# A change to a kernel

A Trainium2 kernel in Tile. Each change is traced through the code before it is run; then its result is given, and at the end why.

## The inputs

From the reference program:

~~~python
kernel_name = 'mk_gnn_ffn_d1_gnn_r16_0338d9'
~~~

The reference program's inputs, by name, type and shape:

~~~text
x: float32 [625, 768]
src: int32 [20000]
dst: int32 [20000]
L0_gnn_W1: float32 [768, 1024]
L0_gnn_a_src1: float32 [4, 256]
L0_gnn_a_dst1: float32 [4, 256]
L0_gnn_b1: float32 [1024]
L0_gnn_g1: float32 [1024]
L0_gnn_be1: float32 [1024]
L0_gnn_Wr1: float32 [768, 1024]
L0_gnn_br1: float32 [1024]
L0_gnn_W2: float32 [1024, 768]
L0_gnn_a_src2: float32 [1, 768]
L0_gnn_a_dst2: float32 [1, 768]
L0_gnn_b2: float32 [768]
L0_gnn_g2: float32 [768]
L0_gnn_be2: float32 [768]
L0_gnn_Wr2: float32 [1024, 768]
L0_gnn_br2: float32 [768]
L0_ffn_ln1_g: float32 [768]
L0_ffn_ln1_b: float32 [768]
L0_ffn_ln2_g: float32 [768]
L0_ffn_ln2_b: float32 [768]
L0_ffn_Wq: float32 [12, 768, 64]
L0_ffn_Wk: float32 [12, 768, 64]
L0_ffn_Wv: float32 [12, 768, 64]
L0_ffn_Wp: float32 [768, 768]
L0_ffn_bp: float32 [768]
L0_ffn_Wg: float32 [768, 8]
L0_ffn_W1: float32 [8, 768, 3072]
L0_ffn_b1: float32 [8, 3072]
L0_ffn_W2: float32 [8, 3072, 768]
L0_ffn_b2: float32 [8, 768]
~~~

## The kernel

This version passes the check below. Parts that the changes do not touch are left out, as marked.

~~~python
from contextlib import ExitStack
import concourse.bass as bass
import concourse.tile as tile
from concourse import mybir
from concourse.bass import ds
from concourse.masks import make_identity
from concourse._compat import with_exitstack
F32 = mybir.dt.float32
F16 = mybir.dt.float16
BF16 = mybir.dt.bfloat16
I32 = mybir.dt.int32
U32 = mybir.dt.uint32
AF = mybir.ActivationFunctionType
OP = mybir.AluOpType
AX = mybir.AxisListType
PSUM = bass.MemoryType.PSUM
DRAM = bass.MemoryType.DRAM
N = 625
R = 125
T = N // R
D = 768
KD = D // 128
HC = 1024
KH = HC // 128
HEADS, HID = 4, 256
NE = 20000
EJ = NE // R
GJ = 8
G = EJ // GJ
SH = (N + 1) // 2
FIELD = 4096.0
PART = 16
ROUND = 12582912.0
H, HS = 12, 64
# ... lines 35 to 41 stand in the diff
NEG = -1.0e30
EPS = 1e-5
ORDER = mybir.DependencyInfo(mybir.DependencyClass.Sync, mybir.DependencyReason.DATA)
def row_bcast(v, n):
    return bass.AP(tensor=v.tensor, offset=v.offset, ap=[[0, R], [1, n]])
@with_exitstack
def gnn_moe_kernel(ctx: ExitStack, tc: tile.TileContext, p, out):
    nc = tc.nc
    const = ctx.enter_context(tc.tile_pool(name="const", bufs=1))
    keep = ctx.enter_context(tc.tile_pool(name="keep", bufs=1))
    small = ctx.enter_context(tc.tile_pool(name="small", bufs=4))
    dram = ctx.enter_context(tc.tile_pool(name="dram", bufs=1, space=DRAM))
    early = ctx.enter_context(ExitStack())
    wp = early.enter_context(tc.tile_pool(name="wp", bufs=4))
    xg = dram.tile([NR, D], F32, name="xg")
    xr = dram.tile([NR, D + 1], F32, name="xr")
    xid = keep.tile([R, T, D + 1], F32, name="xid")
    x = xid[:, :, :D]
    nc.gpsimd.iota(xid.bitcast(I32)[:, :, D:D + 1].rearrange("p t o -> p (t o)"),
                   pattern=[[R, T]], base=0, channel_multiplier=1)
# ... lines 62 to 69 left out
    ident = const.tile([128, 128], F32, name="ident")
# ... lines 71 to 75 left out
    nc.gpsimd.affine_select(before32, before32, pattern=[[1, R]], compare_op=OP.is_gt, fill=0.0,
                            base=0, channel_multiplier=-1)
    before = const.tile([R, R], BF16, name="before")
    nc.vector.tensor_copy(before, before32)
    ones = const.tile([R, R], BF16, name="ones")
    nc.vector.memset(ones, 1.0)
    idr = ident[:R, :R]
# ... lines 83 to 99 left out
    with tc.tile_pool(name="gnn", bufs=1) as gp:
        C = gp.tile([R, T, N], F32, name="C")
        yT = gp.tile([128, KD, N], F32, name="yT")
        xl = gp.tile([R, T, HC], F32, tag="xl", name="xl1")
        rows = gp.tile([R, HEADS, N], F32, tag="rows", name="rows1")
# ... lines 105 to 109 left out
        with tc.tile_pool(name="oneh", bufs=12) as op_, \
                tc.tile_pool(name="cps", bufs=1, space=PSUM) as cps_, \
                tc.tile_pool(name="pps", bufs=3, space=PSUM) as pps:
# ... lines 113 to 123 left out
            iota = etile([N], "iota", F16)
# ... lines 125 to 128 left out
            dst = etile([G, GJ], "dst")
            nc.vector.tensor_copy(dst, edges[:, 1])
            src = etile([G, GJ], "src")
# ... lines 132 to 136 left out
            past = etile([G, GJ], "past")
# ... lines 138 to 141 left out
            pt0 = pps.tile([128, 512], F32, tag="p1", name="pt0")
# ... lines 143 to 202 left out
                        tp = pps.tile([128, 4, 128], F32, tag="p1", name="tpy")
# ... lines 204 to 209 left out
                        pp = pps.tile([128, 512], F32, tag="p1", name="pp1")
# ... lines 211 to 223 left out
                    tp = pps.tile([128, 4, 128], F32, tag="p1", name="tpa1")
# ... lines 225 to 268 left out
            ptot = pps.tile([128, 512], F32, tag="p1", name="ptot")
# ... lines 270 to 288 left out
        with tc.tile_pool(name="gw", bufs=3) as gw, \
                tc.tile_pool(name="gps", bufs=3, space=PSUM) as ps:
            def turn(dst, src, k, t):
                tp = ps.tile([128, 8, 128], F32, tag="p2", name="tp")
                for i in range(k):
                    nc.tensor.transpose(tp[:, i, :R], src[:, i * 128:(i + 1) * 128], idr)
                nc.scalar.copy(dst[:, :, cols(t)], tp[:, :k, :R])
# ... lines 296 to 311 left out
                            junk = gw.tile([R, HC], F32, tag="hw", name="junk")
# ... lines 313 to 315 left out
                rows = gp.tile([R, HEADS, N], F32, tag="rows", name="rows2")
# ... lines 317 to 352 left out
            w2 = halves("w2", p["L0_gnn_W2"], KH, 384)
# ... lines 354 to 359 left out
            for t in range(T):
                agg, inv = gather_messages(t, HEADS, pieces, xl, rows, al)
                pr = ps.tile([128, 1024], F32, tag="p2", name="pr")
                for i in range(2):
                    for c in range(KD):
                        nc.tensor.matmul(pr[:R, i * 512:(i + 1) * 512], yT[:, c, cols(t)],
                                         wr1[i][:, c, :], start=(c == 0), stop=(c == KD - 1))
                hw = gw.tile([R, HC], F32, tag="hw", name="hw1")
                for h in range(HEADS):
                    c = slice(h * HID, (h + 1) * HID)
                    nc.vector.scalar_tensor_tensor(hw[:, c], agg[:R, c], inv[:, h:h + 1], b1[:, c],
                                                   op0=OP.mult, op1=OP.add)
                norm_affine(hw, hw, HC, g1, be1)
# ... lines 373 to 385 stand in the diff
            rows, al = alphas(xl, 1, D, p["L0_gnn_a_src2"], p["L0_gnn_a_dst2"])
            b2 = load_bc("bc2", p["L0_gnn_b2"], D)
            g2 = load_bc("bc3", p["L0_gnn_g2"], D)
            be2 = load_bc("bc0", p["L0_gnn_be2"], D)
            br2 = load_bc("bc1", p["L0_gnn_br2"], D)
            pieces = [[(0, 0, 384), (512, 384, 384)]]
            for t in range(T):
                agg, inv = gather_messages(t, 1, pieces, xl, rows, al)
                pr = ps.tile([128, 2, 512], F32, tag="p2", name="pr2")
# ... lines 395 to 398 left out
                hw = gw.tile([R, HC], F32, tag="hw", name="hw2")
                for i in range(2):
                    c = slice(i * 384, (i + 1) * 384)
                    nc.vector.scalar_tensor_tensor(hw[:, c], agg[:R, i * 512:i * 512 + 384],
                                                   inv[:, 0:1], b2[:, c], op0=OP.mult, op1=OP.add)
                norm_affine(hw[:, :D], hw[:, :D], D, g2, be2)
                nc.vector.tensor_add(x[:, t, :], x[:, t, :], hw[:, :D])
                nc.vector.tensor_add(x[:, t, :], x[:, t, :], br2)
                xv = x[:, t, :].rearrange("p (i c) -> p i c", i=2)
                nc.vector.tensor_add(xv, xv, pr[:R, :, :384])
    pos = [keep.tile([R, 1], I32, name=f"pos{t}") for t in range(T)]
    nblk = keep.tile([1, 1], I32, name="nblk")
# ... lines 411 to 432 stand in the diff
            nc.gpsimd.dma_start(bb, p["L0_ffn_b1"][i * E // 2:(i + 1) * E // 2, :]
                                .rearrange("e (k p) -> (e k) p", p=128))
            tb = ps.tile([128, 512], F32, tag="tp", name="tb")
            nc.tensor.transpose(tb[:, :half], bb, ident[:half, :half])
            nc.vector.tensor_copy(bT_all[:, i * E // 2:(i + 1) * E // 2, :],
                                  tb[:, :half].rearrange("p (e k) -> p e k", k=NK))
        def head_weights(name, w, which=(0, 1)):
            got = []
            for i in which:
                t_ = wp.tile([128, 3072], F32, tag="w", name=f"{name}{i}")
                v_ = t_[:, :KD * 384].rearrange("p (k n) -> p k n", k=KD)
# ... lines 444 to 449 left out
        def turn(dst, src, k, t):
            for a in range(0, k, 3):
                tp = ps.tile([128, 512], F32, tag="tp", name="tp")
                for i in range(3):
                    nc.tensor.transpose(tp[:, i * R:(i + 1) * R],
                                        src[:, (a + i) * 128:(a + i + 1) * 128], idr)
                nc.scalar.copy(dst[:, a:a + 3, cols(t)],
                               tp[:, :3 * R].rearrange("p (k t) -> p k t", k=3))
        xx = ap.tile([R, T, D], F32, name="xx")
        hT = ap.tile([128, KD, N], F32, tag="xT", name="hT")
        for t in range(T):
            mu, rs = norm_stats(x[:, t, :], D)
            nc.vector.tensor_scalar(xx[:, t, :], x[:, t, :], mu, rs, op0=OP.subtract, op1=OP.mult)
            hw = aw.tile([R, 2, N], F32, tag="e", name="h", bufs=2)
            hw = hw.rearrange("p h n -> p (h n)")[:, :D]
# ... lines 465 to 468 left out
        nc.gpsimd.affine_select(later, later, pattern=[[-1, N]], compare_op=OP.is_ge, fill=NEG,
                                base=(T - 1) * R, channel_multiplier=1)
        v = a1.tile([R, T, D], F32, name="v")
        w = head_weights("L0_ffn_Wv", p["L0_ffn_Wv"])
        for t in range(T):
            for i in range(2):
                pp = ps.tile([128, 512], F32, tag="p1", name="pv")
                for c in range(KD):
                    nc.tensor.matmul(pp[:R, :384], hT[:, c, cols(t)], w[i][:, c, :],
                                     start=(c == 0), stop=(c == KD - 1))
                (nc.scalar.copy if i else nc.vector.tensor_copy)(v[:, t, i * 384:(i + 1) * 384],
                                                                 pp[:R, :384])
        wq, wk = [], []
# ... lines 482 to 492 stand in the diff
        qk = {}
        def queries_keys(j):
            i, c0 = j // 3, (j % 3) * 128
            qk[j] = [aw.tile([128, N], F32, name=n, bufs=2) for n in ("qT", "kT")]
            for dst, w, scale in ((qk[j][0], wq[i], D ** -0.5), (qk[j][1], wk[i], 1.0)):
                for a, b in ((0, SH), (SH, N)):
                    pp = ps.tile([128, 512], F32, tag="p1", name="pq")
                    for c in range(KD):
                        nc.tensor.matmul(pp[:, :b - a], w[:, c, c0:c0 + 128], hT[:, c, a:b],
# ... lines 502 to 505 left out
        def weigh(j, t):
            n = (t + 1) * R
            if n <= 512:
                both = ps.tile([128, 2, 512], F32, tag="sc", name="sc")
                sc = [both[:R, h, :n] for h in range(2)]
            else:
                sc = [ps.tile([128, 1024], F32, tag="sc", name="sc")[:R, :n] for h in range(2)]
# ... lines 513 to 528 left out
            rd = aw.tile([R, 2, HS], F32, name="rd")
# ... lines 530 to 533 left out
            eT = aw.tile([128, 2, T, R], F32, tag="eT", name="eT", bufs=2)[:R]
            blocks = [(h, u) for h in range(2) for u in range(t + 1)]
            for k in range(0, len(blocks), 4):
                tp = ps.tile([128, 512], F32, tag="tp", name="tpe")
# ... lines 538 to 549 left out
        def mix(j, t):
            eT, rd = state.pop((j, t))
            o = ps.tile([128, 512], F32, tag="p1", name="o")
            for u in range(t + 1):
                for h in range(2):
                    c = (2 * j + h) * HS
                    nc.tensor.matmul(o[h * HS:(h + 1) * HS, :R], v[:, u, c:c + HS], eT[:, h, u, :],
                                     start=(u == 0), stop=(u == t))
            rb = ps.tile([128, 512], F32, tag="tp", name="rdT")
            nc.tensor.transpose(rb[:, :R], rd.rearrange("p h s -> p (h s)"), idr)
# ... lines 560 to 568 stand in the diff
                    nc.tensor.transpose(tp[:, i * R:(i + 1) * R],
                                        src[:, (k + i) * 128:(k + i + 1) * 128], idr)
                nc.scalar.copy(dst[:, k:k + 3, :], tp[:, :3 * R].rearrange("p (k t) -> p k t", k=3))
            return dst
        def finish(t):
            pp = ps.tile([128, 2, 512], F32, tag="sc", name="po")
            for i in range(2):
                for c in range(KD):
                    nc.tensor.matmul(pp[:R, i, :384], aT[:, c, cols(t)], wpj[i][:, c, :],
# ... lines 578 to 618 stand in the diff
            nc.vector.tensor_scalar(ohr[:, t, :], io8, rot[:, 0:1], rot[:, 1:2], op0=OP.subtract,
                                    op1=OP.is_equal)
        for _ in queries_keys(0):
            pass
        units = [(j, t) for j in range(H // 2) for t in range(T)]
        ahead = iter(())
        for i in range(len(units) + 2):
            if i < len(units):
                j, t = units[i]
                if t == 0:
                    for _ in ahead:
                        pass
                    ahead = queries_keys(j + 1) if j + 1 < H // 2 else iter(())
                weigh(j, t)
                next(ahead, None)
            if 1 <= i <= len(units):
# ... lines 635 to 902 stand in the diff
    'L0_gnn_b2', 'L0_gnn_g2', 'L0_gnn_be2', 'L0_gnn_Wr2', 'L0_gnn_br2', 'L0_ffn_ln1_g',
    'L0_ffn_ln1_b', 'L0_ffn_ln2_g', 'L0_ffn_ln2_b', 'L0_ffn_Wq', 'L0_ffn_Wk', 'L0_ffn_Wv',
    'L0_ffn_Wp', 'L0_ffn_bp', 'L0_ffn_Wg', 'L0_ffn_W1', 'L0_ffn_b1', 'L0_ffn_W2', 'L0_ffn_b2',
]
def kernel(**inputs):
    import numpy as _np
    import concourse.bacc as _bacc
# ... lines 910 to 914 left out
    for name in _INS:
        a = _np.ascontiguousarray(inputs[name])
        arrays[f"in_{name}_dram"] = a
        args[name] = nc.dram_tensor(f"in_{name}_dram", a.shape, _mybir.dt.from_np(a.dtype),
                                    kind="ExternalInput").ap()
# ... lines 920 to 924 left out
~~~

## The check

Each version is built for the chip and then run in the instruction-level simulator with its race detector on. The run must end, and the outputs must be finite and agree with the reference within bounds. A version can fail by a data race, a semaphore race, a deadlock, NaN or inf, wrong values, a read of memory that it has not written, or a refusal by the build. The simulator fills memory that was never written with NaN and refuses most reads of bytes that still belong to an earlier tile. Tile gives a tile its slot at its first write; tiles of one tag take their slots in the order in which the code first writes them, while other ready work may be reordered; a deadlock over slots is found when the kernel is built.

## Change 1, to the kernel above

~~~diff
--- before.py
+++ after.py
@@ -35,7 +35,8 @@
 E, DF = 8, 3072
 B = 128
 NS = E * 2 + N // B
-NR = 1024
+RE = 640
+NR = E * RE + B
 FC = 1024
 NFC = DF // FC
 NK = DF // 128
@@ -373,13 +374,6 @@
                 nc.vector.scalar_tensor_tensor(hw, hw, 0.0, pr[:R, :], op0=OP.max, op1=OP.add)
                 nc.vector.tensor_add(hw, hw, br1)
                 turn(h1T, hw, KH, t)
-            zt = gw.tile([128, HC], F32, tag="hw", name="zt")
-            nc.vector.memset(zt[:, :D], 0.0)
-            nc.gpsimd.iota(zt.bitcast(I32)[:, D:D + 1], pattern=[[0, 1]], base=N,
-                           channel_multiplier=0)
-            for buf, w in ((xg, D), (xr, D + 1)):
-                nc.gpsimd.dma_start(buf.rearrange("(b p) d -> p b d", p=B),
-                                    zt[:, None, :w].to_broadcast([128, buf.shape[0] // B, w]))
             wr2 = halves("wr2", p["L0_gnn_Wr2"], KH, 384)
             xl = gp.tile([R, T, HC], F32, tag="xl", name="xl2")
             project(h1T, KH, w2, 384, xl)
@@ -411,22 +405,23 @@
     table = keep.tile([1, 4, NS + 1], I32, name="table")
     first = keep.tile([1, 1], I32, name="first")
     bT_all = keep.tile([128, E, NK], F32, name="bT_all")
-    with tc.tile_pool(name="att", bufs=1) as a1, \
-            tc.tile_pool(name="aw", bufs=3) as aw, \
-            tc.tile_pool(name="rt", bufs=1) as ap, \
-            tc.tile_pool(name="aps", bufs=2, space=PSUM) as ps:
+    sx = ctx.enter_context(tc.tile_pool(name="sx", bufs=1, side="right"))
+    rt = ctx.enter_context(ExitStack())
+    ap = rt.enter_context(tc.tile_pool(name="rt", bufs=1, side="right"))
+    with tc.tile_pool(name="att", bufs=1) as a1, tc.tile_pool(name="aw", bufs=3) as aw,             tc.tile_pool(name="aps", bufs=2, space=PSUM) as ps:
         def load_v(b, v):
             nc.gpsimd.dma_start(b, row_bcast(v, D))
             return b
         l1 = a1.tile([R, 2, D], F32, tag="aT", name="l1")
         l1g = load_v(l1[:, 0, :], p["L0_ffn_ln1_g"])
         l1b = load_v(l1[:, 1, :], p["L0_ffn_ln1_b"])
-        bp, l2g, l2b = (load_v(ap.tile([R, D], F32, name=n), p["L0_ffn_" + m])
+        bp, l2g, l2b = (load_v(ap.tile([B, D], F32, tag=n, name=n)[:R], p["L0_ffn_" + m])
                         for n, m in (("bp", "bp"), ("l2g", "ln2_g"), ("l2b", "ln2_b")))
         wg = ap.tile([128, KD, E], F32, name="wg")
         nc.gpsimd.dma_start(wg, p["L0_ffn_Wg"].rearrange("(k p) e -> p k e", p=128))
-        b2e = ap.tile([E, D], F32, name="b2e")
-        nc.gpsimd.dma_start(b2e, p["L0_ffn_b2"])
+        zt = ap.tile([B, D + 1], F32, tag="zt", name="zt")
+        nc.vector.memset(zt[:, :D], 0.0)
+        nc.gpsimd.iota(zt.bitcast(I32)[:, D:D + 1], pattern=[[0, 1]], base=N, channel_multiplier=0)
         half = E * NK // 2
         for i in range(2):
             bb = aw.tile([half, 128], F32, name="bb", bufs=2)
@@ -482,11 +477,19 @@
         for i in range(2):
             wq.append(head_weights("L0_ffn_Wq", p["L0_ffn_Wq"], (i,))[0])
             wk.append(head_weights("L0_ffn_Wk", p["L0_ffn_Wk"], (i,))[0])
+        sp_order = ExitStack()
+        sp_order.enter_context(tc.manual_schedule(engines={mybir.EngineType.SP}))
         wpj = []
         for i in range(2):
             wpj.append(a1.tile([128, KD, 384], F32, name=f"wpj{i}"))
             nc.sync.dma_start(wpj[i], p["L0_ffn_Wp"][:, i * 384:(i + 1) * 384]
                               .rearrange("(k p) n -> p k n", p=128))
+        nb = NR // B
+        for buf, w in ((xg, D), (xr, D + 1)):
+            v_ = buf.rearrange("(p b) d -> p b d", b=nb)
+            for b in range(0, nb, 8):
+                n = min(8, nb - b)
+                nc.sync.dma_start(v_[:, b:b + n, :], zt[:, None, :w].to_broadcast([B, n, w]))
         h2 = ap.tile([R, T, D], F32, tag="xT", name="h2")
         lg = ap.tile([R, T, E], F32, name="lg")
         aT = a1.tile([128, KD, N], F32, tag="aT", name="aT")
@@ -560,9 +563,7 @@
             rdT = aw.tile([128, R], F32, name="rdT", bufs=2)
             nc.scalar.copy(rdT, rb[:, :R])
             nc.vector.tensor_mul(aT[:, j, cols(t)], o[:, :R], rdT)
-        def tile_turned(src, name):
-            dst = aw.tile([128, 2, T, R], F32, tag="eT", name=name, bufs=2)
-            dst = dst.rearrange("p h u t -> p (h u) t")[:, :KD, :]
+        def tile_turned(src, dst):
             for k in range(0, KD, 3):
                 tp = ps.tile([128, 512], F32, tag="tp", name="tp")
                 for i in range(3):
@@ -578,41 +579,65 @@
                                      start=(c == 0), stop=(c == KD - 1))
             xv = xx[:, t, :].rearrange("p (i c) -> p i c", i=2)
             nc.vector.tensor_add(xv, xv, pp[:R, :, :384])
-            nc.vector.tensor_add(xx[:, t, :], xx[:, t, :], bp)
             norm_affine(h2[:, t, :], xx[:, t, :], D, l2g, l2b)
         def gate(t):
-            h2T = tile_turned(h2[:, t, :], "h2T")
+            if t < T - 1:
+                h2T = aw.tile([128, 2, T, R], F32, tag="eT", name="h2T", bufs=2)
+                h2T = h2T.rearrange("p h u t -> p (h u) t")[:, :KD, :]
+            else:
+                h2T = ap.tile([128, KD, R], F32, name="h2T")
+            tile_turned(h2[:, t, :], h2T)
             pl = ps.tile([128, 512], F32, tag="p1", name="pl")
             for c in range(KD):
                 nc.tensor.matmul(pl[:R, :E], h2T[:, c, :], wg[:, c, :],
                                  start=(c == 0), stop=(c == KD - 1))
             nc.vector.tensor_copy(lg[:, t, :], pl[:R, :E])
         ef = ap.tile([R, T], F32, name="ef")
-        oh = ap.tile([R, T, E], F32, name="oh")
+        oh = ap.tile([R, T, E], BF16, name="oh")
         ohr = ap.tile([R, T, E], BF16, name="ohr")
         io8 = ap.tile([R, E], F32, name="io8")
         nc.gpsimd.iota(io8, pattern=[[1, E]], base=0, channel_multiplier=0,
                        allow_small_or_imprecise_dtypes=True)
-        down8 = ap.tile([R, E], F32, name="down8")
-        nc.gpsimd.iota(down8, pattern=[[-1, E]], base=E, channel_multiplier=0,
-                       allow_small_or_imprecise_dtypes=True)
         origin = ap.tile([R, 1], F32, name="origin")
+        def best(a):
+            mx = small.tile([R, 8], F32, name="mx")
+            nc.vector.max(mx, a)
+            mi = small.tile([R, 8], U32, name="mi")
+            nc.vector.max_index(mi, mx, a)
+            return mi[:, 0:1]
         def choose(t):
-            mx = small.tile([R, 8], F32, name="mx")
-            nc.vector.max(mx, lg[:, t, :])
-            mi = small.tile([R, 8], U32, name="mi")
-            nc.vector.max_index(mi, mx, lg[:, t, :])
-            nc.vector.tensor_copy(ef[:, t:t + 1], mi[:, 0:1])
+            nc.vector.tensor_copy(ef[:, t:t + 1], best(lg[:, t, :]))
+            nc.vector.tensor_scalar(oh[:, t, :], io8, ef[:, t:t + 1], None, op0=OP.is_equal)
             if t == 0:
-                ohb = ap.tile([R, E], BF16, name="ohb")
-                nc.vector.tensor_scalar(ohb, io8, ef[:, 0:1], None, op0=OP.is_equal)
                 pc = ps.tile([128, 512], F32, tag="p1", name="pc")
-                nc.tensor.matmul(pc[:R, :E], ones, ohb, start=True, stop=True)
-                key = ap.tile([R, E], F32, name="key")
-                nc.vector.scalar_tensor_tensor(key, pc[:R, :E], 0.0, down8, op0=OP.is_gt, op1=OP.mult)
-                nc.vector.tensor_reduce(origin, key, AX.X, OP.max)
-                nc.vector.tensor_scalar(origin, origin, -1.0, float(E), op0=OP.mult, op1=OP.add)
+                nc.tensor.matmul(pc[:R, :E], ones, oh[:, 0, :], start=True, stop=True)
+                c0 = small.tile([R, E], F32, name="c0")
+                nc.vector.tensor_copy(c0, pc[:R, :E])
+                nc.vector.tensor_copy(origin, best(c0))
                 nc.vector.tensor_copy(first, origin[0:1, :])
+        scatters = {}
+        def scatter(buf, src, t):
+            s = nc.gpsimd.indirect_dma_start(
+                out=buf, out_offset=bass.IndirectOffsetOnAxis(ap=pos[t], axis=0),
+                in_=src, in_offset=None)
+            for q in scatters.setdefault(id(buf), []):
+                tc.declare_no_dep(s.ins, q.ins, reason="other rows")
+            scatters[id(buf)].append(s)
+        def send(t):
+            pk = ps.tile([128, 512], F32, tag="p1", name="pk")
+            for s in range(t + 1):
+                nc.tensor.matmul(pk[:R, :E], before if s == t else ones, oh[:, s, :],
+                                 start=(s == 0), stop=(s == t))
+            rank = small.tile([R, E], F32, name="rank")
+            slot = small.tile([R, 1], F32, name="slot")
+            nc.vector.tensor_tensor_reduce(rank, pk[:R, :E], oh[:, t, :], scale=1.0, scalar=0.0,
+                                           op0=OP.mult, op1=OP.add, accum_out=slot)
+            nc.vector.scalar_tensor_tensor(pos[t], ef[:, t:t + 1], float(RE), slot, op0=OP.mult,
+                                           op1=OP.add)
+            scatter(xg, h2[:, t, :], t)
+            nc.vector.tensor_add(x[:, t, :], x[:, t, :], xx[:, t, :])
+            scatter(xr, xid[:, t, :], t)
+        def rotate(t):
             rot = small.tile([R, 2], F32, name="rot")
             nc.vector.tensor_sub(rot[:, 0:1], ef[:, t:t + 1], origin)
             nc.vector.tensor_scalar(rot[:, 1:2], rot[:, 0:1], 0.0, float(E), op0=OP.is_lt, op1=OP.mult)
@@ -635,268 +660,243 @@
                 turn_probs(*units[i - 1])
             if i >= 2:
                 j, t = units[i - 2]
+                if j == H // 2 - 1 and t:
+                    gate(t - 1)
+                    choose(t - 1)
+                    send(t - 1)
+                    rotate(t - 1)
                 mix(j, t)
+                if j == 0:
+                    nc.vector.tensor_add(xx[:, t, :], xx[:, t, :], bp)
                 if j == H // 2 - 1:
                     finish(t)
-                    if t:
-                        gate(t - 1)
-                        choose(t - 1)
-        gate(T - 1)
-        choose(T - 1)
-        pk = ps.tile([128, 1024], F32, tag="sc", name="pk")
-        for s in range(T):
-            nc.tensor.matmul(pk[:R, 512:512 + E], ones, ohr[:, s, :], start=(s == 0), stop=(s == T - 1))
-        for t in range(T):
-            for s in range(t + 1):
-                nc.tensor.matmul(pk[:R, t * E:(t + 1) * E], before if s == t else ones, ohr[:, s, :],
-                                 start=(s == 0), stop=(s == t))
-        def row8(name, n=1):
-            return ap.tile([R, n, E] if n > 1 else [R, E], F32, name=name)
-        cnt = pk[:R, 512:512 + E]
-        full, left = row8("full"), row8("left")
-        nc.vector.tensor_scalar(full, cnt, 0.5 - B / 2, 1.0 / B, op0=OP.add, op1=OP.mult)
-        nc.vector.tensor_scalar(full, full, ROUND, -ROUND, op0=OP.add, op1=OP.add)
-        nc.vector.scalar_tensor_tensor(left, full, -float(B), cnt, op0=OP.mult, op1=OP.add)
-        over = row8("over", 4)
-        for i in range(4):
-            nc.vector.tensor_scalar(over[:, i, :], left, 32.0 * i, None, op0=OP.is_gt)
-        kinds = row8("kinds", 3)
-        nc.vector.tensor_add(kinds[:, 0, :], full, over[:, 3, :])
-        nc.vector.tensor_sub(kinds[:, 1, :], over[:, 1, :], over[:, 3, :])
-        nc.vector.tensor_sub(kinds[:, 2, :], over[:, 0, :], over[:, 1, :])
-        nc.vector.tensor_add(kinds[:, 2, :], kinds[:, 2, :], over[:, 2, :])
-        nc.vector.tensor_sub(kinds[:, 2, :], kinds[:, 2, :], over[:, 3, :])
-        size = row8("size", 2)
-        nc.vector.scalar_tensor_tensor(size[:, 0, :], kinds[:, 0, :], 2.0, kinds[:, 1, :],
-                                       op0=OP.mult, op1=OP.add)
-        nc.vector.scalar_tensor_tensor(size[:, 0, :], size[:, 0, :], 2.0, kinds[:, 2, :],
-                                       op0=OP.mult, op1=OP.add)
-        nc.vector.tensor_add(size[:, 1, :], kinds[:, 0, :], kinds[:, 1, :])
-        nc.vector.tensor_add(size[:, 1, :], size[:, 1, :], kinds[:, 2, :])
-        inc = [size]
-        for i in range(3):
-            s = 1 << i
-            a = row8(f"inc{i}", 2)
-            nc.vector.tensor_copy(a[:, :, :s], inc[-1][:, :, :s])
-            nc.vector.tensor_add(a[:, :, s:], inc[-1][:, :, s:], inc[-1][:, :, :E - s])
-            inc.append(a)
-        inc = inc[-1]
-        base = row8("base", 2)
-        nc.vector.tensor_sub(base, inc, size)
-        prod = ap.tile([R, T, E], F32, name="prod")
-        nc.vector.scalar_tensor_tensor(
-            prod, base[:, None, 0, :].to_broadcast([R, T, E]), 32.0,
-            pk[:R, :T * E].rearrange("p (t e) -> p t e", t=T), op0=OP.mult, op1=OP.add)
-        nc.vector.tensor_mul(prod, prod, ohr)
-        slot = ap.tile([R, T], F32, name="slot")
-        nc.vector.tensor_reduce(slot, prod, AX.X, OP.add)
-        scatters = []
-        for t in range(T):
-            nc.vector.tensor_copy(pos[t], slot[:, t:t + 1])
-            s = nc.gpsimd.indirect_dma_start(
-                out=xg, out_offset=bass.IndirectOffsetOnAxis(ap=pos[t], axis=0),
-                in_=h2[:, t, :], in_offset=None)
-            for q in scatters:
-                tc.declare_no_dep(s.ins, q.ins, reason="other rows")
-            scatters.append(s)
-        nc.vector.tensor_copy(nblk, inc[0:1, 1, E - 1:E])
-        ios = ap.tile([1, NS, E], F32, name="ios")
-        nc.gpsimd.iota(ios, pattern=[[1, NS], [0, E]], base=0, channel_multiplier=0,
-                       allow_small_or_imprecise_dtypes=True)
-        ioe = ap.tile([1, NS, E], F32, name="ioe")
-        nc.gpsimd.iota(ioe, pattern=[[0, NS], [1, E]], base=0, channel_multiplier=0,
-                       allow_small_or_imprecise_dtypes=True)
-        sel = ap.tile([1, NS, E], F32, name="sel")
-        nc.vector.tensor_tensor(sel, inc[0:1, None, 1, :].to_broadcast([1, NS, E]), ios, op=OP.is_le)
-        tabf = ap.tile([1, 4, NS + 1], F32, name="tabf")
-        nc.vector.memset(tabf, 0.0)
-        who = ap.tile([1, NS], F32, name="who")
-        nc.vector.tensor_reduce(who, sel, AX.X, OP.add)
-        nc.vector.tensor_scalar_min(who, who, float(E - 1))
-        nc.vector.tensor_tensor(sel, ioe, who[:, :, None].to_broadcast([1, NS, E]), op=OP.is_equal)
-        mine = ap.tile([1, 4, NS], F32, name="mine")
-        for i, a in enumerate((base[0:1, 0, :], base[0:1, 1, :], kinds[0:1, 0, :], kinds[0:1, 1, :])):
-            m = ap.tile([1, NS, E], F32, name=f"mine{i}")
-            nc.vector.tensor_mul(m, sel, a[:, None, :].to_broadcast([1, NS, E]))
-            nc.vector.tensor_reduce(mine[:, i, :], m, AX.X, OP.add)
-        unit, begin, wides, has64 = (mine[:, i, :] for i in range(4))
-        loc = ap.tile([1, 4, NS], F32, name="loc")
-        nc.vector.tensor_sub(loc[:, 0, :], ios[:, :, 0], begin)
-        nc.vector.tensor_scalar(tabf[:, 1, 1:NS], loc[:, 0, 1:], 0.0, None, op0=OP.is_equal)
-        nc.vector.tensor_sub(loc[:, 1, :], loc[:, 0, :], wides)
-        nc.vector.scalar_tensor_tensor(loc[:, 2, :], loc[:, 1, :], 0.0, has64, op0=OP.is_equal,
-                                       op1=OP.mult)
-        nc.vector.tensor_scalar(loc[:, 3, :], loc[:, 1, :], 0.0, 2.0, op0=OP.is_ge, op1=OP.mult)
-        nc.vector.tensor_sub(tabf[:, 2, :NS], loc[:, 3, :], loc[:, 2, :])
-        nc.vector.tensor_scalar(loc[:, 1, :], loc[:, 1, :], 0.0, -2.0, op0=OP.max, op1=OP.mult)
-        nc.vector.scalar_tensor_tensor(unit, loc[:, 0, :], 4.0, unit, op0=OP.mult, op1=OP.add)
-        nc.vector.tensor_add(unit, unit, loc[:, 1, :])
-        nc.vector.tensor_scalar(tabf[:, 3, :NS], unit, float((NR - B) // 32), None, op0=OP.min)
-        nc.vector.tensor_scalar(who, who, origin[0:1, :], None, op0=OP.add)
-        nc.vector.tensor_scalar(loc[:, 2, :], who, float(E), -float(E), op0=OP.is_ge, op1=OP.mult)
-        nc.vector.tensor_add(tabf[:, 0, :NS], who, loc[:, 2, :])
-        nc.vector.tensor_copy(table, tabf)
-        for t in range(T):
-            nc.vector.tensor_scalar(oh[:, t, :], io8, ef[:, t:t + 1], None, op0=OP.is_equal)
-            pt = ps.tile([128, 512], F32, tag="p1", name="pt")
-            nc.tensor.matmul(pt[:E, :R], oh[:, t, :], idr, start=True, stop=True)
-            ohT = aw.tile([E, R], F32, name="ohT")
-            nc.vector.tensor_copy(ohT, pt[:E, :R])
-            pb = ps.tile([128, 2, 512], F32, tag="sc", name="pb")
-            for i in range(2):
-                nc.tensor.matmul(pb[:R, i, :384], ohT, b2e[:, i * 384:(i + 1) * 384],
-                                 start=True, stop=True)
-            nc.vector.tensor_add(x[:, t, :], x[:, t, :], xx[:, t, :])
-            xv = x[:, t, :].rearrange("p (i c) -> p i c", i=2)
-            nc.vector.tensor_add(xv, xv, pb[:R, :, :384])
-        scatters = []
-        for t in range(T):
-            s = nc.gpsimd.indirect_dma_start(
-                out=xr, out_offset=bass.IndirectOffsetOnAxis(ap=pos[t], axis=0),
-                in_=xid[:, t, :], in_offset=None)
-            for q in scatters:
-                tc.declare_no_dep(s.ins, q.ins, reason="other rows")
-            scatters.append(s)
     early.close()
-    W1, W2 = p["L0_ffn_W1"], p["L0_ffn_W2"]
-    with tc.tile_pool(name="ew", bufs=1, reuse_waits="tile") as ew, \
-            tc.tile_pool(name="mw", bufs=2, reuse_waits="tile") as mw, \
-            tc.tile_pool(name="mps", bufs=2, space=PSUM, reuse_waits="tile") as ps:
-        order = [(0, 0), (0, 1), (1, 0), (0, 2), (1, 1), (1, 2)]
-        w1, w2 = [None] * NFC, [None] * NFC
-        for l, c in order:
-            (w2 if l else w1)[c] = ew.tile([128, FC // 128, D] if l else [128, KD, FC], F32,
-                                           name=f"ew{l}_{c}")
-        def load_weights(e, **cond):
-            for l, c in order:
-                if l:
-                    for k in range(0, FC // 128, 4):
-                        nc.sync.dma_start(
-                            w2[c][:, k:k + 4, :],
-                            W2[ds(e, 1), c * FC + k * 128:c * FC + (k + 4) * 128, :]
-                            .rearrange("o (k p) d -> p (o k) d", p=128), **cond)
-                else:
-                    for k in range(0, KD, 3):
-                        nc.sync.dma_start(
-                            w1[c][:, k:k + 3, :],
-                            W1[ds(e, 1), k * 128:(k + 3) * 128, c * FC:(c + 1) * FC]
-                            .rearrange("o (k p) f -> p (o k) f", p=128), **cond)
-        load_weights(nc.values_load(first[0:1, 0:1], engines=[mybir.EngineType.SP], min_val=0,
-                                    max_val=E - 1))
-        xb = ew.tile([B, D], F32, name="xb")
-        xbT = ew.tile([128, KD, B], F32, name="xbT")
-        def turn_block():
-            for k0, k1 in ((0, 4), (4, KD)):
-                tp = ps.tile([128, 4, 128], F32, tag="tp", name="tpx")
-                for k in range(k0, k1):
-                    nc.tensor.transpose(tp[:, k - k0, :], xb[:, k * 128:(k + 1) * 128], ident)
-                got = nc.vector.tensor_copy(xbT[:, k0:k1, :], tp[:, :k1 - k0, :])
-            return got
-        first_rows = nc.scalar.dma_start(xb, xg[:B, :])
-        first_turned = turn_block()
-        n_blk = nc.values_load(nblk[0:1, 0:1], min_val=1, max_val=NS)
-        with tc.For_i(0, n_blk, 1, iteration_sync="reg_based") as i:
-            e = nc.values_load(table[0:1, 0, ds(i, 1)], min_val=0, max_val=E - 1)
-            new = nc.values_load(table[0:1, 1, ds(i, 1)], min_val=0, max_val=1)
-            kind = nc.values_load(table[0:1, 2, ds(i, 1)], min_val=0, max_val=2)
-            pool = [mybir.EngineType.Pool]
-            row = nc.values_load(table[0:1, 3, ds(i, 1)], engines=pool, min_val=0,
-                                 max_val=(NR - B) // 32)
-            row_next = nc.values_load(table[0:1, 3, ds(i + 1, 1)], engines=pool, min_val=0,
-                                      max_val=(NR - B) // 32)
-            load_weights(e, cond=new)
-            nc.gpsimd.dma_start(xb, xg[ds(row_next * 32, B), :])
-            rb = mw.tile([B, D + 1], F32, name="rb")
-            nc.gpsimd.dma_start(rb, xr[ds(row * 32, B), :])
-            bT = mw.tile([128, NK], F32, name="bT")
-            s = nc.vector.tensor_copy(bT, bT_all[:, ds(e, 1), :].rearrange("p o k -> p (o k)"))
-            tc.add_manual_dep(s.ins, first_rows.ins.name, ORDER)
-            idx = mw.tile([B, 1], I32, name="idx")
-            nc.vector.tensor_copy(idx, rb.bitcast(I32)[:, D:D + 1])
-            py = ps.tile([128, 2, 512], F32, name="py", bufs=1)
-            yo = mw.tile([B, D], F32, name="yo")
-            yv = yo.rearrange("p (i c) -> p i c", i=2)
-            rv = rb[:, :D].rearrange("p (i c) -> p i c", i=2)
-            def turned(ph, n=512):
-                hb = mw.tile([128, 512], F32, name="hb")
-                nc.vector.tensor_copy(hb[:, :n], ph[:, :n])
-                return hb
-            def relu(hbT, hb, cols, n=4):
-                tp = ps.tile([128, 4, 128], F32, tag="tp", name="tph")
-                for k in range(n):
-                    nc.tensor.transpose(tp[:, k, :], hb[:, k * 128:(k + 1) * 128], ident)
-                for k, a, b, f in cols:
-                    nc.scalar.activation(hbT[:, k, a:b], tp[:, k, a:b], AF.Relu, bias=bT[:, f:f + 1])
-            def pipelined(n, first, second):
-                hb = first(0)
-                for c in range(n):
-                    nxt = first(c + 1) if c + 1 < n else None
-                    if c == n - 2:
-                        turn_block()
-                    second(c, hb)
-                    hb = nxt
-            def put(n):
-                s = nc.gpsimd.indirect_dma_start(
-                    out=out, out_offset=bass.IndirectOffsetOnAxis(ap=idx[:n], axis=0),
-                    in_=yo[:n], in_offset=None, bounds_check=N - 1, oob_is_err=False)
-                tc.add_manual_dep(s.ins, first_turned.ins.name, ORDER)
-            with tc.If(kind == 0) as cmp:
-                def first_(c):
-                    ph = ps.tile([128, 512], F32, tag="ph", name="phw")
-                    w, o = w1[c // 2], (c % 2) * 512
-                    for k in range(KD):
-                        nc.tensor.matmul(ph, xbT[:, k, :], w[:, k, o:o + 512],
-                                         start=(k == 0), stop=(k == KD - 1))
-                    return turned(ph)
-                def second(c, hb):
-                    hbT = mw.tile([128, 4, 128], F32, name="hbT")
-                    relu(hbT, hb, [(k, 0, B, 4 * c + k) for k in range(4)])
-                    for k in range(4):
-                        for i in range(2):
-                            nc.tensor.matmul(py[:, i, :384], hbT[:, k, :],
-                                             w2[c // 2][:, 4 * (c % 2) + k, i * 384:(i + 1) * 384],
-                                             start=(c == 0 and k == 0),
-                                             stop=(c == 2 * NFC - 1 and k == 3))
-                pipelined(2 * NFC, first_, second)
-                nc.vector.tensor_add(yv, rv, py[:, :, :384])
-                put(B)
-            def narrow(M):
-                P = B // M
-                C = FC // P
-                def first_(c):
-                    ph = ps.tile([128, 512], F32, tag="ph", name="phn")
-                    for k in range(KD):
-                        for g in range(P):
-                            nc.tensor.matmul(ph[g * M:(g + 1) * M, :C], xbT[:, k, :M],
-                                             w1[c][:, k, g * C:(g + 1) * C],
-                                             start=(k == 0), stop=(k == KD - 1))
-                    return turned(ph, C)
-                def second(c, hb):
-                    hbT = mw.tile([128, 4, 128], F32, name="hbT")
-                    n = C // 128
-                    relu(hbT, hb, [(k, g * M, (g + 1) * M, 8 * c + n * g + k)
-                                   for k in range(n) for g in range(P)], n)
-                    for k in range(n):
-                        for i in range(2):
-                            for g in range(P):
-                                nc.tensor.matmul(py[g * M:(g + 1) * M, i, :384],
-                                                 hbT[:, k, g * M:(g + 1) * M],
-                                                 w2[c][:, n * g + k, i * 384:(i + 1) * 384],
-                                                 start=(c == 0 and k == 0),
-                                                 stop=(c == NFC - 1 and k == n - 1))
-                pipelined(NFC, first_, second)
-                part = mw.tile([M, P - 1, 2, 384], F32, tag="part", name="part", bufs=1)
-                for g in range(1, P):
-                    nc.scalar.copy(part[:, g - 1], py[g * M:(g + 1) * M, :, :384])
-                nc.vector.tensor_add(yv[:M], rv[:M], py[:M, :, :384])
-                for g in range(1, P):
-                    nc.vector.tensor_add(yv[:M], yv[:M], part[:, g - 1])
-                put(M)
-            with cmp.Else():
-                with tc.If(kind == 1) as cmp2:
-                    narrow(64)
-                with cmp2.Else():
-                    narrow(32)
+    W1, W2, b2 = p["L0_ffn_W1"], p["L0_ffn_W2"], p["L0_ffn_b2"]
+    pool, SP, DVE = mybir.EngineType.Pool, mybir.EngineType.SP, mybir.EngineType.DVE
+    first_e = nc.values_load(first[0:1, 0:1], engines=[SP, pool, DVE], min_val=0, max_val=E - 1)
+    w1, w2 = [None] * NFC, [None] * NFC
+    def piece(ew, l, c):
+        (w2 if l else w1)[c] = ew.tile([128, FC // 128, D] if l else [128, KD, FC], F32,
+                                       name=f"ew{l}_{c}")
+    def load_piece(e, l, c, **cond):
+        if l:
+            for k in range(0, FC // 128, 4):
+                nc.sync.dma_start(
+                    w2[c][:, k:k + 4, :],
+                    W2[ds(e, 1), c * FC + k * 128:c * FC + (k + 4) * 128, :]
+                    .rearrange("o (k p) d -> p (o k) d", p=128), **cond)
+        else:
+            for k in range(0, KD, 3):
+                nc.sync.dma_start(
+                    w1[c][:, k:k + 3, :],
+                    W1[ds(e, 1), k * 128:(k + 3) * 128, c * FC:(c + 1) * FC]
+                    .rearrange("o (k p) f -> p (o k) f", p=128), **cond)
+    def load_bias(e, **cond):
+        nc.sync.dma_start(b2b, b2[ds(e, 1), :].to_broadcast([B, D]), **cond)
+    ewa = ctx.enter_context(tc.tile_pool(name="ewa", bufs=1, reuse_waits="tile"))
+    mw = ctx.enter_context(tc.tile_pool(name="mw", bufs=2, reuse_waits="tile"))
+    ps = ctx.enter_context(tc.tile_pool(name="rps", bufs=1, space=PSUM, reuse_waits="tile"))
+    sp = ctx.enter_context(tc.tile_pool(name="sps", bufs=2, space=PSUM, reuse_waits="tile"))
+    piece(ewa, 0, 0)
+    piece(ewa, 1, 0)
+    load_piece(first_e, 0, 0)
+    load_piece(first_e, 1, 0)
+    b2b = mw.tile([B, D], F32, name="b2b", bufs=1)
+    load_bias(first_e)
+    def turn_block(dst, src):
+        for k0, k1 in ((0, 4), (4, KD)):
+            tp = sp.tile([128, 4, 128], F32, tag="tp", name="tpx")
+            for k in range(k0, k1):
+                nc.tensor.transpose(tp[:, k - k0, :], src[:, k * 128:(k + 1) * 128], ident)
+            got = nc.vector.tensor_copy(dst[:, k0:k1, :], tp[:, :k1 - k0, :])
+        return got
+    def sums_so_far(row):
+        rb = mw.tile([B, D + 1], F32, name="rb")
+        nc.gpsimd.dma_start(rb, xr[ds(row, B), :])
+        return rb
+    def biases(e):
+        bT = mw.tile([128, NK], F32, name="bT")
+        return bT, nc.vector.tensor_copy(bT, bT_all[:, ds(e, 1), :].rearrange("p o k -> p (o k)"))
+    def run_step(M, xT, turn_next, bT, rb, after=None):
+        P = B // M
+        C = 512 if P == 1 else FC // P
+        n = DF // (C * P)
+        K = C // 128
+        py = sp.tile([128, 2, 512], F32, name="py", bufs=1)
+        hb, hbT = {}, {}
+        def into(c):
+            ph = sp.tile([128, 512], F32, name="ph")
+            w, o = (w1[c // 2], (c % 2) * C) if P == 1 else (w1[c], 0)
+            for k in range(KD):
+                for g in range(P):
+                    nc.tensor.matmul(ph[g * M:(g + 1) * M, :C], xT[:, k, :M],
+                                     w[:, k, o + g * C:o + (g + 1) * C],
+                                     start=(k == 0), stop=(k == KD - 1))
+            hb[c] = mw.tile([128, 512], F32, name="hb")
+            nc.vector.tensor_copy(hb[c][:, :C], ph[:, :C])
+        def turn(c):
+            tp = sp.tile([128, 4, 128], F32, tag="tp", name="tph")
+            for k in range(K):
+                nc.tensor.transpose(tp[:, k, :], hb[c][:, k * 128:(k + 1) * 128], ident)
+            hbT[c] = mw.tile([128, 4, 128], F32, name="hbT")
+            for k in range(K):
+                for g in range(P):
+                    f, r = c * P * K + g * K + k, slice(g * M, (g + 1) * M)
+                    nc.scalar.activation(hbT[c][:, k, r], tp[:, k, r], AF.Relu, bias=bT[:, f:f + 1])
+        def out_of(c):
+            w, o = (w2[c // 2], (c % 2) * K) if P == 1 else (w2[c], 0)
+            for k in range(K):
+                for i in range(2):
+                    for g in range(P):
+                        nc.tensor.matmul(py[g * M:(g + 1) * M, i, :384],
+                                         hbT[c][:, k, g * M:(g + 1) * M],
+                                         w[:, o + g * K + k, i * 384:(i + 1) * 384],
+                                         start=(c == 0 and k == 0), stop=(c == n - 1 and k == K - 1))
+        got = None
+        with tc.manual_schedule(engines={mybir.EngineType.PE}):
+            into(0)
+            into(1)
+            turn(0)
+            for c in range(n):
+                if c + 2 < n:
+                    into(c + 2)
+                elif c + 2 == n:
+                    got = turn_next()
+                if c + 1 < n:
+                    turn(c + 1)
+                out_of(c)
+        idx = mw.tile([B, 1], I32, name="idx")
+        nc.vector.tensor_copy(idx[:M], rb.bitcast(I32)[:M, D:D + 1])
+        yo = mw.tile([B, D], F32, name="yo")
+        nc.vector.tensor_add(yo[:M], rb[:M, :D], b2b[:M])
+        yv = yo.rearrange("p (i c) -> p i c", i=2)[:M]
+        for g in range(P):
+            nc.vector.tensor_add(yv, yv, py[g * M:(g + 1) * M, :, :384])
+        s = nc.gpsimd.indirect_dma_start(
+            out=out, out_offset=bass.IndirectOffsetOnAxis(ap=idx[:M], axis=0),
+            in_=yo[:M], in_offset=None, bounds_check=N - 1, oob_is_err=False)
+        if after is not None:
+            tc.add_manual_dep(s.ins, after.ins.name, ORDER)
+        return got
+    xa = sx.tile([B, D], F32, name="xa")
+    nc.gpsimd.dma_start(xa, xg[ds(first_e * RE, B), :])
+    ra = sums_so_far(first_e * RE)
+    xaT = sx.tile([128, KD, B], F32, name="xaT")
+    turn_block(xaT, xa)
+    gate(T - 1)
+    choose(T - 1)
+    send(T - 1)
+    rotate(T - 1)
+    pc = ps.tile([128, 512], F32, tag="p1", name="cnt")
+    for i, n in ((0, T), (1, T - 1)):
+        for s in range(n):
+            nc.tensor.matmul(pc[:1, i * E:(i + 1) * E], ones[:, :1], ohr[:, s, :], start=(s == 0),
+                             stop=(s == n - 1))
+    def row8(name, *shape):
+        return ap.tile([1, *shape], F32, name=name)
+    done = row8("done", 1)
+    nc.vector.tensor_scalar(done, pc[:1, E:E + 1], float(B), None, op0=OP.min)
+    cnt = row8("cnt", E)
+    nc.vector.tensor_copy(cnt, pc[:1, :E])
+    nc.vector.tensor_sub(cnt[:, 0:1], cnt[:, 0:1], done)
+    kinds = row8("kinds", 4, E)
+    units, n128, n64, n32 = (kinds[:, i, :] for i in range(4))
+    nc.vector.tensor_scalar(units, cnt, 1.0 / 32, 31.0 / 64, op0=OP.mult, op1=OP.add)
+    nc.vector.tensor_scalar(units, units, ROUND, -ROUND, op0=OP.add, op1=OP.add)
+    nc.vector.tensor_scalar(n128, units, 0.25, -0.375, op0=OP.mult, op1=OP.add)
+    nc.vector.tensor_scalar(n128, n128, ROUND, -ROUND, op0=OP.add, op1=OP.add)
+    rest = row8("rest", E)
+    nc.vector.scalar_tensor_tensor(rest, n128, -4.0, units, op0=OP.mult, op1=OP.add)
+    nc.vector.tensor_scalar(n64, rest, 1.5, None, op0=OP.is_gt)
+    nc.vector.scalar_tensor_tensor(n32, n64, -2.0, rest, op0=OP.mult, op1=OP.add)
+    size = row8("size", E)
+    nc.vector.tensor_add(size, n128, n64)
+    nc.vector.tensor_add(size, size, n32)
+    inc = [size]
+    for i in range(3):
+        s = 1 << i
+        a = row8(f"inc{i}", E)
+        nc.vector.tensor_copy(a[:, :s], inc[-1][:, :s])
+        nc.vector.tensor_add(a[:, s:], inc[-1][:, s:], inc[-1][:, :E - s])
+        inc.append(a)
+    inc = inc[-1]
+    base = row8("base", E)
+    nc.vector.tensor_sub(base, inc, size)
+    nc.vector.tensor_copy(nblk, inc[:, E - 1:E])
+    ios = row8("ios", NS, E)
+    nc.gpsimd.iota(ios, pattern=[[1, NS], [0, E]], base=0, channel_multiplier=0,
+                   allow_small_or_imprecise_dtypes=True)
+    ioe = row8("ioe", NS, E)
+    nc.gpsimd.iota(ioe, pattern=[[0, NS], [1, E]], base=0, channel_multiplier=0,
+                   allow_small_or_imprecise_dtypes=True)
+    sel = row8("sel", NS, E)
+    nc.vector.tensor_tensor(sel, inc[:, None, :].to_broadcast([1, NS, E]), ios, op=OP.is_le)
+    tabf = row8("tabf", 4, NS + 1)
+    nc.vector.memset(tabf, 0.0)
+    who = row8("who", NS)
+    nc.vector.tensor_reduce(who, sel, AX.X, OP.add)
+    nc.vector.tensor_scalar_min(who, who, float(E - 1))
+    nc.vector.tensor_tensor(sel, ioe, who[:, :, None].to_broadcast([1, NS, E]), op=OP.is_equal)
+    mine = row8("mine", 3, NS)
+    for i, a in enumerate((base, n128, n64)):
+        m = row8(f"mine{i}", NS, E)
+        nc.vector.tensor_mul(m, sel, a[:, None, :].to_broadcast([1, NS, E]))
+        nc.vector.tensor_reduce(mine[:, i, :], m, AX.X, OP.add)
+    begin, wides, has64 = (mine[:, i, :] for i in range(3))
+    loc = row8("loc", 4, NS)
+    at, past, u, w_ = (loc[:, i, :] for i in range(4))
+    nc.vector.tensor_sub(at, ios[:, :, 0], begin)
+    nc.vector.tensor_scalar(u, who, 0.0, None, op0=OP.is_gt)
+    nc.vector.scalar_tensor_tensor(tabf[:, 1, :NS], at, 0.0, u, op0=OP.is_equal, op1=OP.mult)
+    nc.vector.tensor_sub(past, at, wides)
+    nc.vector.scalar_tensor_tensor(u, past, 0.0, has64, op0=OP.is_equal, op1=OP.mult)
+    nc.vector.tensor_scalar(w_, past, 0.0, 2.0, op0=OP.is_ge, op1=OP.mult)
+    nc.vector.tensor_sub(tabf[:, 2, :NS], w_, u)
+    nc.vector.tensor_scalar(w_, past, 0.0, -64.0, op0=OP.max, op1=OP.mult)
+    nc.vector.scalar_tensor_tensor(at, at, float(B), w_, op0=OP.mult, op1=OP.add)
+    nc.vector.tensor_scalar(u, who, 0.0, None, op0=OP.is_equal)
+    nc.vector.scalar_tensor_tensor(at, u, done, at, op0=OP.mult, op1=OP.add)
+    nc.vector.tensor_scalar(who, who, origin[0:1, :], None, op0=OP.add)
+    nc.vector.tensor_scalar(u, who, float(E), -float(E), op0=OP.is_ge, op1=OP.mult)
+    nc.vector.tensor_add(who, who, u)
+    nc.vector.tensor_copy(tabf[:, 0, :NS], who)
+    nc.vector.scalar_tensor_tensor(at, who, float(RE), at, op0=OP.mult, op1=OP.add)
+    nc.vector.tensor_scalar(tabf[:, 3, :NS], at, float(NR - B), None, op0=OP.min)
+    nc.vector.tensor_copy(table, tabf)
+    rt.close()
+    ewb = ctx.enter_context(tc.tile_pool(name="ewb", bufs=1, reuse_waits="tile"))
+    for l, c in ((0, 1), (1, 1), (0, 2), (1, 2)):
+        piece(ewb, l, c)
+        load_piece(first_e, l, c)
+    xb = ewb.tile([B, D], F32, name="xb")
+    xbT = ewb.tile([128, KD, B], F32, name="xbT")
+    row_0 = nc.values_load(table[0:1, 3, 0:1], engines=[pool], min_val=0, max_val=NR - B)
+    first_rows = nc.gpsimd.dma_start(xb, xg[ds(row_0, B), :])
+    bT, _ = biases(first_e)
+    first_turned = run_step(B, xaT, lambda: turn_block(xbT, xb), bT, ra)
+    n_blk = nc.values_load(nblk[0:1, 0:1], min_val=1, max_val=NS)
+    sp_order.close()
+    with tc.For_i(0, n_blk, 1, iteration_sync="reg_based") as i:
+        e = nc.values_load(table[0:1, 0, ds(i, 1)], min_val=0, max_val=E - 1)
+        new = nc.values_load(table[0:1, 1, ds(i, 1)], min_val=0, max_val=1)
+        kind = nc.values_load(table[0:1, 2, ds(i, 1)], min_val=0, max_val=2)
+        row = nc.values_load(table[0:1, 3, ds(i, 1)], engines=[pool], min_val=0, max_val=NR - B)
+        row_next = nc.values_load(table[0:1, 3, ds(i + 1, 1)], engines=[pool], min_val=0,
+                                  max_val=NR - B)
+        for l, c in ((0, 0), (0, 1), (1, 0), (0, 2), (1, 1), (1, 2)):
+            load_piece(e, l, c, cond=new)
+        load_bias(e, cond=new)
+        nc.gpsimd.dma_start(xb, xg[ds(row_next, B), :])
+        rb = sums_so_far(row)
+        bT, s = biases(e)
+        tc.add_manual_dep(s.ins, first_rows.ins.name, ORDER)
+        with tc.If(kind == 0) as cmp:
+            run_step(B, xbT, lambda: turn_block(xbT, xb), bT, rb, first_turned)
+        with cmp.Else():
+            with tc.If(kind == 1) as cmp2:
+                run_step(64, xbT, lambda: turn_block(xbT, xb), bT, rb, first_turned)
+            with cmp2.Else():
+                run_step(32, xbT, lambda: turn_block(xbT, xb), bT, rb, first_turned)
 _INS = [
     'x', 'src', 'dst', 'L0_gnn_W1', 'L0_gnn_a_src1', 'L0_gnn_a_dst1', 'L0_gnn_b1', 'L0_gnn_g1',
     'L0_gnn_be1', 'L0_gnn_Wr1', 'L0_gnn_br1', 'L0_gnn_W2', 'L0_gnn_a_src2', 'L0_gnn_a_dst2',
~~~

### Trace

1. Hunks in order.
- Constants: `RE = 640`, `NR = 8*640+128 = 5248`; DRAM `xg`, `xr` grow.
- The `zt` fill leaves pool `gw`.
- New right-side pools `sx`, `rt`; `bp`, `l2g`, `l2b` become [128, D] tiles cut to R; `b2e` goes; `zt` now in `ap`.
- SP manual order opens; the fill of `xg`/`xr` is issued on SP in chunks of 8 blocks.
- `tile_turned` takes `dst` and still uses the global `ps`, tag "tp".
- `gate`, `choose`, `send`, `rotate`: per-tile rank, `pos[t]`, scatters with `declare_no_dep`.
- Unit loop: tiles 0..3 are routed inside; the `bp` add moves to j == 0.
- Tail: pools `ewa`, `mw`, `rps` (rebinds `ps`, bufs=1), `sps`, `ewb`; an early 128-row step; new table; loop with `run_step`.

2. Fill. `nb = 41`; chunks start at b = 0, 8, .., 40, the last with n = 1. All 5248 rows get zeros, and index N = 625 in `xr`. `bounds_check=N - 1` drops such rows. The scatters write the same tensors after the fill; `declare_no_dep` only links scatter to scatter, so that edge stays.

3. The `bp` move. `xx[t]` gets `bp` at j = 0 and the projection at j = 5 in `finish(t)`; same sum. `send(t-1)` runs one trip after `finish(t-1)`, and `send(4)` after the loop. `h2` (tag "xT") is written in `finish` after the last `queries_keys` read of `hT`; unchanged.

4. Rank. `pk` is one group per tile: `ones` for s < t, `before` for s == t, `start=(s == 0)`. `pos = ef*640 + rank`, rank at most 624, inside the expert's region. Rows are unique per token, which makes "other rows" true among the scatters. `tensor_tensor_reduce` has one PSUM input. `pos[t]` is written as I32 from an exact fp32 value.

5. PSUM in the tail. After the rebinding, `gate(4)` takes "tp" and "p1" from `rps`: 2 banks. `sps`: "tp" 2, "ph" 2, "py" 2 banks. Total 8 of 8. In "p1" with one slot, `pl`, `pk`, `cnt` are each read out before the next is written. In `tile_turned` each `tp` is copied before the next. No cycle.

6. `pc` holds two groups in one bank: columns 0..7 (s = 0..4), then 8..15 (s = 0..3). The first group is finished before the second `start`. The Trainium skill, "PSUM — Partial Sum Buffer", states that this clears bits, not data, so columns 0..7 stay readable.

7. Early read against late scatter. `xa` reads `xg[first_e*640 : +128]` and `ra` reads `xr` after scatters 0..3; `scatter(xg, ., 4)` follows in program order and carries no exemption against these reads. Tile tracks that write-after-read. So `xa` holds tiles 0..3 only, with `done = min(count in tiles 0..3 of origin, 128)`; rows past `done` carry index 625 in `ra` and are dropped. The loop resumes the origin expert at `at + done`. Consistent with `ohr` column 0 being the origin.

8. Table arithmetic. `units`: cnt 0 gives 0.484→0; cnt 1 gives 0.516→1; 32 gives 1.484→1; 33→2. `n128`: units 3 gives 0.375→0; 4 gives 0.625→1. rest 3 gives n64 = 1, n32 = 1. Rows: past = 0 at `wides*128`; past = 1 at (wides+1)*128 − 64. Kinds 0, 1, 2 follow. `new` is 1 only at a first step with who > 0; the origin's weights are loaded before. If the origin has cnt 0, step 0 has who ≥ 1, new = 1. Entry NS of row 3 is 0 from the memset. An over-read past a region: the last narrow step reads 128 rows but uses M; max row is clamped to 5120. Are rows within M past cnt foreign? Not with drawn inputs spread over 8 experts. `n_blk` ≥ 1 since tile 4 has 125 tokens left; at most 4+16 = NS.

9. `run_step`, M = 128: C = 512, n = 6, K = 4. PE order: into0, into1, turn0, into2, turn1, out0, ... `ph` 2 slots: `ph0` is freed by the copy to `hb0`. `hb` 2 slots: `hb2` needs `hb0` released by turn0, which precedes. `hbT1` and `hbT0` live together; `hbT2` (turn2) comes after out0. At c = 4, `turn_next` overwrites `xbT` after into5. No cycle. M = 32: C = 256, n = 3, K = 2; bias index c*8+g*2+k matches `w1[c]` columns g*256+k*128 and `w2` row g*2+k. `ph` groups use separate quadrants.

10. New operand: `tensor_add(yv, yv, py[g*M:(g+1)*M, ...])`, SBUF input at partition 0, PSUM input at 32g or 64. The Trainium skill, "VectorE: DVE Perf Modes", says the back end compares start partitions of SBUF inputs; here only one input is SBUF, so that refusal does not apply. Folding into `yv[:M]` gives the same sum as `part`.

11. `rb` slots: `ra` lives through the early step, one slot; the loop makes its own. `b2b` has bufs=1, reloaded with `cond=new` before `yo` reads it; ordered by the tile. `ra` is read only before the loop.

12. SBUF in the tail, per partition. `ewa` 24576 × 2 = 49152. `ewb` 4 × 24576 + 3072 + 3072 = 104448. `sx` 6144. `mw`: `b2b` 3072, `rb` 2×3076, `hb` 4096, `hbT` 4096, `yo` 6144, `bT`, `idx` about 300: about 23.9 KB. `keep`: `xid` 15380, `bT_all` 768. `const` shown: 512+250+250+500. Sum about 201 KB = 196 KiB against about 208 KiB; unseen constants (lines 62 to 99) and `small` add to it. Before `rt.close()`: `ewa`, `mw`, `sx`, `keep`, `rt` (about 15+15+12+3+few KB) is far lower. During attention `sx` adds 6 KB, `zt` 3 KB, `h2T` 3 KB, less `b2e` 3 KB, beside `wp` 48 KB; that total is about 49+16+6+55 (rt)+49 (att)+34 (aw), near 209 KB = 204 KiB; `aw` lines are partly left out, so it cannot be closed.

13. SP order. `manual_schedule` on SP spans `wpj`, fill, `first_e` load, pieces. The fill needs only `zt`; `ewa` loads wait for attention's release, which needs no later SP work. `ewb` loads wait for release of `rt`/attention memory, which depends on gate(4) and the table, on PE, DVE, Pool. PE manual order covers only `run_step`. `sp_order.close()` comes after `early.close()`, not nested with pools, but a separate stack. Pool closing: `rt` is right side and closes above `sx`; `early` closes `wp` on the left after `att`. Stack order holds per side.

14. Early step's scatter to `out` against the loop: Tile's tracking of `out`; rows differ. `xb` first load is read by `turn_block` before the loop's reload.

15. Weighing. No fault certain from the printed lines. Possible: SBUF space in attention or tail, or a builder refusal of the partition-offset add or the manual schedule, all met at build. The riskiest new access is the early read of `xg`/`xr` before `send(T - 1)`, closed by the tracked scatter order and `done`. The version is expected to pass.

Verdict before the run: it passes the check (chance of passing: 57 in 100).

### Result

The version deadlocked.

~~~text
DeadlockException: Deadlock detected!
Tile h2T_6080 (needed by I-6085, InstTensorCopy from kernel.py::572) is waiting for a slot of tag 'eT' of pool 'aw' (bufs=2); all of that tag's slots are held by eT_6014, eT_6068.
Tile rdT_6137 (needed by I-6138, InstMatmult from kernel.py::562) is waiting for a slot of tag 'tp' of pool 'aps' (bufs=2); all of that tag's slots are held by tp_6081, tp_6086.
Tile rd_6181 (needed by I-6182, InstReciprocal from kernel.py::533) is waiting for a slot of tag 'rd' (without tag= or offset=, a tile's tag is its name) of pool 'aw' (bufs=3); all of that tag's slots are held by rd_5977, rd_6012, rd_6066.
Tile po_6352 (needed by I-6353, InstMatmult from kernel.py::578) is waiting for a slot of tag 'sc' of pool 'aps' (bufs=2); all of that tag's slots are held by po_6142, po_6251.
If the tiles on a line above must be live at the same time, raise bufs= for their tag or give some of them another tag.
  line 921, in kernel: with _tile.TileContext(nc) as tc:
~~~

## Trying a fix

The message's first line says h2T_6080 waits for an "eT" slot while eT_6014 and eT_6068 hold both. In trip `i`, `turn_probs(*units[i - 1])` has made the second eT, and the first belongs to `units[i - 2]`, whose reader is `mix(j, t)`. The change moved `gate(t - 1)` ahead of that `mix`. So h2T needs the slot that `mix` frees, while `mix` must write `o` (tag "p1") after gate's `pl`, and `pl` needs h2T. Gate's tp_6081 and tp_6086 also hold back rdT_6137; the po and rd lines follow from the stalled `mix`. A repair must let `mix` free its eT first. Moving the call ahead of `gate` does so without a third slot. The tail's `gate(T - 1)` uses pool `ap` and is free of the slip.

~~~diff
--- before.py
+++ after.py
@@ -661,4 +661,5 @@
             if i >= 2:
                 j, t = units[i - 2]
+                mix(j, t)
                 if j == H // 2 - 1 and t:
                     gate(t - 1)
@@ -666,5 +667,4 @@
                     send(t - 1)
                     rotate(t - 1)
-                mix(j, t)
                 if j == 0:
                     nc.vector.tensor_add(xx[:, t, :], xx[:, t, :], bp)
~~~

With `mix` first, its matmuls release the older eT, h2T takes that slot, and gate's matmuls release it before the next trip's eT needs one. Tags "p1" and "tp" then serve `mix` before `gate`, as in the passing kernel. No tile or byte is added, and `finish(t)` still follows the routing of tile t - 1. The remaining risk is a fault hidden so far in the rewritten tail, in its slots, SP order or values; this weighs less than the clear cycle removed. Chance of passing: 82 in 100.

The patched version passed the check.

The run confirms that calling `mix` before `gate` ends the deadlock, and that the rewritten tail hid no second fault under this check; the patched version was not run on a chip. The patch cures the fault. It gives up the change's place for routing ahead of `mix`; routing still precedes `finish(t)`. By the slot rule a tag of its own for `h2T` would also break the wait and keep that place; so "A repair must let `mix` free its eT first" is too strict.

## Why change 1 failed

The check's rule decides the case: tiles of one tag are first written in code order, so `mix` could not pass the moved `gate` in tag "p1" however ready its own inputs were. The message does not name that edge; the rule and the printed lines give it. The kernel before the change shares the tag "eT" too, but calls `gate` after `mix`, whose matmuls free one slot first. The cycle is real.

On a chip. The build stops while the instructions are being ordered, so no program exists and nothing reaches a chip.

The trace in hindsight. No step counted slots in the attention unit loop. Step 1 did not record that `gate` and `choose`, which already ran inside that loop, now stand above `mix(j, t)`. Step 3 checked data order ("`send(t-1)` runs one trip after `finish(t-1)`") and the tag "xT", not the tags "eT" and "p1". Step 5's "No cycle" covered only the tail's `rps`. It was assumed that `h2T` still found a slot.

The printed `tag="eT"`, `bufs=2` on both tiles, the tag "p1" of `pl` and `o`, `state.pop((j, t))` in `mix` and the loop order were enough to find the cycle. Step 15's "No fault certain from the printed lines" is false.

Step 12's "55 (rt)" is above its own "15+15+12+3+few KB"; the printed tiles, with the tail's `row8` tiles, give about 52 KB, and left-out lines may add to it. The code behind the other risks in step 15 (space, the partition-offset add, the manual schedule) is unchanged in the patched version, which built and passed in the simulator.

To carry over. When a call that writes a new tile is moved, count the live tiles of each tag it uses at the new position against `bufs`. If no slot is free there, check whether the reader that would free one must itself wait for the moved call, for example because it writes a tile of a tag that code order gives to the moved call first.
